# Reload of the parked residual into SBUF for the run-of-three output add, and the semaphore count that guards it

A Trainium2 kernel in raw Bass, reviewed for correctness before it was run.

## The reference

~~~python
import numpy as np
import jax
import jax.numpy as jnp
def _softmax(x, axis=-1):
    return jax.nn.softmax(x, axis=axis)
def _gelu(x):
    return jax.nn.gelu(x, approximate=True)
def _silu(x):
    return jax.nn.silu(x)
def _sigmoid(x):
    return jax.nn.sigmoid(x)
def _layernorm(x, axis=-1, eps=1e-05):
    m = jnp.mean(x, axis=axis, keepdims=True)
    v = jnp.var(x, axis=axis, keepdims=True)
    return (x - m) / jnp.sqrt(v + eps)
def _scatter_add(tgt, idx, src, axis=0):
    return tgt.at[idx].add(src)
def _segment_sum(src, seg, n):
    return jax.ops.segment_sum(src, seg, n)
kernel_name = 'mk_audio_tower_d1_tok_audfeat512_r4_6cce78'
def setup_inputs(seed: int=0):
    np.random.seed(seed)
    _w = jnp.asarray
    def _rec_inputs():
        import jax
        import jax.numpy as jnp
        _rk = jax.random.key(seed)
        x = -7.10856e-05 + 0.999911 * jax.random.normal(jax.random.fold_in(_rk, 1), (64, 750, 128), jnp.float32)
        return x
    x = _rec_inputs()
    def _L0_tok_setup():
        import jax, jax.numpy as jnp
        import numpy as np
        import math
        B, T, D = (32, 1024, 128)
        P, S = (16, 8)
        E = 128
        def _compute_patch_pad(T, P, S):
            if T <= 0:
                return 0
            if T < P:
                return P - T
            n_patches = math.ceil((T - P) / S) + 1
            return max(0, (n_patches - 1) * S + P - T)
        key = jax.random.key(seed)
        k1, k2, k3 = jax.random.split(key, 3)
        x = jax.random.normal(k1, (B, T, D), dtype=jnp.float32)
        bound = 1.0 / math.sqrt(P * D)
        W = jax.random.uniform(k2, (E, P * D), dtype=jnp.float32, minval=-bound, maxval=bound)
        b = jax.random.uniform(k3, (E,), dtype=jnp.float32, minval=-bound, maxval=bound)
        return {'x': x, 'W': W, 'b': b}
    _L0_tok_all = _L0_tok_setup()
    _L0_tok_in = {k: v for k, v in _L0_tok_all.items() if k in ('W', 'b')}
    del _L0_tok_all
    def _L0_attn_setup():
        import jax, jax.numpy as jnp
        import numpy as np
        import math
        DIM = 128
        HEADS = 8
        DIM_HEAD = 64
        INNER = HEADS * DIM_HEAD
        B = 2
        N = 512
        def _alibi_slopes(heads):
            def pow2(n):
                start = 2 ** (-2 ** (-(math.log2(n) - 3)))
                return [start * start ** i for i in range(n)]
            if math.log2(heads).is_integer():
                return pow2(heads)
            cp2 = 2 ** math.floor(math.log2(heads))
            return pow2(cp2) + pow2(2 * cp2)[0::2][:heads - cp2]
        def _proj(xp, w1, wd):
            y = jnp.einsum('ed,bdn->ben', w1, xp)
            y = wd[None, :, 0:1] * y[..., :-2] + wd[None, :, 1:2] * y[..., 1:-1] + wd[None, :, 2:3] * y[..., 2:]
            return y
        def _split_heads(y, b, n):
            return y.reshape(b, HEADS, DIM_HEAD, n).transpose(0, 1, 3, 2)
        key = jax.random.key(seed)
        ks = jax.random.split(key, 9)
        s = 0.02
        return {'x': jax.random.normal(ks[0], (B, N, DIM), dtype=jnp.float32), 'gamma': jnp.ones((DIM,), jnp.float32), 'beta': jnp.zeros((DIM,), jnp.float32), 'wq1': jax.random.normal(ks[1], (INNER, DIM), jnp.float32) * s, 'wqd': jax.random.normal(ks[2], (INNER, 3), jnp.float32) * s, 'wk1': jax.random.normal(ks[3], (INNER, DIM), jnp.float32) * s, 'wkd': jax.random.normal(ks[4], (INNER, 3), jnp.float32) * s, 'wv1': jax.random.normal(ks[5], (INNER, DIM), jnp.float32) * s, 'wvd': jax.random.normal(ks[6], (INNER, 3), jnp.float32) * s, 'wout': jax.random.normal(ks[7], (DIM, INNER), jnp.float32) * s}
    _L0_attn_all = _L0_attn_setup()
    _L0_attn_in = {k: v for k, v in _L0_attn_all.items() if k in ('gamma', 'beta', 'wq1', 'wqd', 'wk1', 'wkd', 'wv1', 'wvd', 'wout')}
    del _L0_attn_all
    def _L0_ffn_setup():
        import jax, jax.numpy as jnp
        import numpy as np
        TOP_K = 2
        key = jax.random.key(seed)
        k1, k2, k3, k4 = jax.random.split(key, 4)
        B, S, D, F, E = (4, 128, 128, 512, 16)
        hidden_states = jax.random.normal(k1, (B, S, D), dtype=jnp.float32)
        gate_weight = jax.random.normal(k2, (E, D), dtype=jnp.float32) * 0.02
        w1 = jax.random.normal(k3, (E, F, D), dtype=jnp.float32) * 0.02
        w2 = jax.random.normal(k4, (E, D, F), dtype=jnp.float32) * 0.02
        return {'hidden_states': hidden_states, 'gate_weight': gate_weight, 'w1': w1, 'w2': w2}
    _L0_ffn_all = _L0_ffn_setup()
    _L0_ffn_in = {k: v for k, v in _L0_ffn_all.items() if k in ('gate_weight', 'w1', 'w2')}
    del _L0_ffn_all
    return {'x': x, 'L0_tok_W': _L0_tok_in['W'], 'L0_tok_b': _L0_tok_in['b'], 'L0_attn_gamma': _L0_attn_in['gamma'], 'L0_attn_beta': _L0_attn_in['beta'], 'L0_attn_wq1': _L0_attn_in['wq1'], 'L0_attn_wqd': _L0_attn_in['wqd'], 'L0_attn_wk1': _L0_attn_in['wk1'], 'L0_attn_wkd': _L0_attn_in['wkd'], 'L0_attn_wv1': _L0_attn_in['wv1'], 'L0_attn_wvd': _L0_attn_in['wvd'], 'L0_attn_wout': _L0_attn_in['wout'], 'L0_ffn_gate_weight': _L0_ffn_in['gate_weight'], 'L0_ffn_w1': _L0_ffn_in['w1'], 'L0_ffn_w2': _L0_ffn_in['w2']}
def reference(x, L0_tok_W, L0_tok_b, L0_attn_gamma, L0_attn_beta, L0_attn_wq1, L0_attn_wqd, L0_attn_wk1, L0_attn_wkd, L0_attn_wv1, L0_attn_wvd, L0_attn_wout, L0_ffn_gate_weight, L0_ffn_w1, L0_ffn_w2):
    import jax
    import jax.numpy as jnp
    def _L0_tok_ref(x, W, b):
        import jax, jax.numpy as jnp
        import numpy as np
        import math
        B, T, D = (32, 1024, 128)
        P, S = (16, 8)
        E = 128
        def _compute_patch_pad(T, P, S):
            if T <= 0:
                return 0
            if T < P:
                return P - T
            n_patches = math.ceil((T - P) / S) + 1
            return max(0, (n_patches - 1) * S + P - T)
        Bx, Tx, Dx = x.shape
        pad = _compute_patch_pad(Tx, P, S)
        if pad > 0:
            x = jnp.pad(x, ((0, 0), (0, pad), (0, 0)))
        T_pad = x.shape[1]
        Np = (T_pad - P) // S + 1
        idx = jnp.arange(Np)[:, None] * S + jnp.arange(P)[None, :]
        patches = x[:, idx, :]
        Wr = W.reshape(E, Dx, P)
        tokens = jnp.einsum('bnpd,edp->bne', patches, Wr) + b
        return tokens
    def _L0_attn_ref(x, gamma, beta, wq1, wqd, wk1, wkd, wv1, wvd, wout):
        import jax, jax.numpy as jnp
        import numpy as np
        import math
        DIM = 128
        HEADS = 8
        DIM_HEAD = 64
        INNER = HEADS * DIM_HEAD
        B = 2
        N = 512
        def _alibi_slopes(heads):
            def pow2(n):
                start = 2 ** (-2 ** (-(math.log2(n) - 3)))
                return [start * start ** i for i in range(n)]
            if math.log2(heads).is_integer():
                return pow2(heads)
            cp2 = 2 ** math.floor(math.log2(heads))
            return pow2(cp2) + pow2(2 * cp2)[0::2][:heads - cp2]
        def _proj(xp, w1, wd):
            y = jnp.einsum('ed,bdn->ben', w1, xp)
            y = wd[None, :, 0:1] * y[..., :-2] + wd[None, :, 1:2] * y[..., 1:-1] + wd[None, :, 2:3] * y[..., 2:]
            return y
        def _split_heads(y, b, n):
            return y.reshape(b, HEADS, DIM_HEAD, n).transpose(0, 1, 3, 2)
        b, n, d = x.shape
        scale = DIM_HEAD ** (-0.5)
        mu = jnp.mean(x, axis=-1, keepdims=True)
        var = jnp.var(x, axis=-1, keepdims=True)
        xn = (x - mu) / jnp.sqrt(var + 1e-05) * gamma + beta
        xp = jnp.pad(xn.transpose(0, 2, 1), ((0, 0), (0, 0), (2, 0)))
        q = _split_heads(_proj(xp, wq1, wqd), b, n) * scale
        k = _split_heads(_proj(xp, wk1, wkd), b, n)
        v = _split_heads(_proj(xp, wv1, wvd), b, n)
        sim = jnp.einsum('bhid,bhjd->bhij', q, k)
        slopes = jnp.asarray(_alibi_slopes(HEADS), dtype=sim.dtype)
        idx = jnp.arange(n)
        bias = -jnp.abs(idx[None, :] - idx[:, None]).astype(sim.dtype)
        sim = sim + bias[None, None] * slopes[None, :, None, None]
        causal = jnp.triu(jnp.ones((n, n), bool), 1)
        sim = jnp.where(causal[None, None], -jnp.finfo(sim.dtype).max, sim)
        attn = jax.nn.softmax(sim, axis=-1)
        out = jnp.einsum('bhij,bhjd->bhid', attn, v)
        out = out.transpose(0, 2, 1, 3).reshape(b, n, INNER)
        return out @ wout.T
    def _L0_ffn_ref(hidden_states, gate_weight, w1, w2):
        import jax, jax.numpy as jnp
        import numpy as np
        TOP_K = 2
        B, S, D = hidden_states.shape
        E = gate_weight.shape[0]
        x = hidden_states.reshape(-1, D)
        gate_logits = x @ gate_weight.T
        top_vals, top_idx = jax.lax.top_k(gate_logits, TOP_K)
        routing_w = jax.nn.softmax(top_vals, axis=-1)
        mask = jnp.any(top_idx[:, :, None] == jnp.arange(E)[None, None, :], axis=1)
        h = jax.nn.silu(jnp.einsum('td,efd->tef', x, w1))
        counts = jnp.sum(mask, axis=0)
        h_sum = jnp.einsum('tef,te->ef', h, mask.astype(h.dtype))
        h_mean = h_sum / jnp.maximum(counts, 1)[:, None].astype(h.dtype)
        y_mean = jnp.einsum('ef,edf->ed', h_mean, w2)
        y_mean = jnp.where((counts > 0)[:, None], y_mean, 0.0)
        out = jnp.einsum('tk,tkd->td', routing_w, y_mean[top_idx])
        return out.reshape(B, S, D)
    h = _L0_tok_ref(x, L0_tok_W, L0_tok_b)
    h = h + _L0_attn_ref(_layernorm(h, axis=-1), L0_attn_gamma, L0_attn_beta, L0_attn_wq1, L0_attn_wqd, L0_attn_wk1, L0_attn_wkd, L0_attn_wv1, L0_attn_wvd, L0_attn_wout)
    h = h + _L0_ffn_ref(_layernorm(h, axis=-1), L0_ffn_gate_weight, L0_ffn_w1, L0_ffn_w2)
    return h
_drawn_inputs = setup_inputs
def setup_inputs(seed=0):
    import zlib
    import numpy as np
    out = dict(_drawn_inputs(seed))
    spreads = {'L0_attn_gamma': (1.0, 0.6), 'L0_attn_beta': (0.0, 0.8)}
    factors = {'L0_attn_wq1': 8.0,
     'L0_attn_wqd': 8.0,
     'L0_attn_wk1': 8.0,
     'L0_attn_wkd': 8.0,
     'L0_attn_wv1': 8.0,
     'L0_attn_wvd': 8.0,
     'L0_attn_wout': 8.0,
     'L0_ffn_gate_weight': 4.966,
     'L0_ffn_w1': 6.077,
     'L0_ffn_w2': 4.783}
    for name, (base, spread) in spreads.items():
        noise = np.random.default_rng([zlib.crc32(name.encode()), seed]).standard_normal(out[name].shape)
        drawn = base * np.exp(spread * noise) if base else spread * noise
        out[name] = jnp.asarray(drawn.astype(out[name].dtype))
    for name, factor in factors.items():
        out[name] = (out[name] * factor).astype(out[name].dtype)
    return out
~~~

## The kernel before

This version read memory that it had not written, or went out of bounds:

~~~text
RuntimeError: Attempt to read data for sbuf tensor resid (id: 51) accessed memory that's partially uninitialized
~~~

Parts that the change does not touch are left out, as marked.

~~~python
from contextlib import ExitStack
import concourse.bass as bass
from concourse import mybir
F32 = mybir.dt.float32
F32R = mybir.dt.float32r
BF16 = mybir.dt.bfloat16
I32 = mybir.dt.int32
U32 = mybir.dt.uint32
ALU = mybir.AluOpType
ACT = mybir.ActivationFunctionType
AXX = mybir.AxisListType.X
B, T, D = 64, 750, 128
P, S = 16, 8
NT = 93
MR = NT + 1
H, DH = 8, 64
E, F = 16, 512
EPS = 1e-5
GB = 4
NG = B // GB
GM = GB * MR
PIECE = 2 * GM
NPIECE = NG * GB
GT = GB * NT
QB = H * DH // 128
NBLK = 3 * QB
CAP = B * NT + 128
ROWS = E * CAP + 128
NTILE = (2 * B * NT + E * 127) // 128
FB = F // 128
ROUND, QUAD = 12, 4
FULL_AFTER = 11
EARLY = 36
NRE = 24
W1P = E * F // (2 * GB)
ESTRIDE = 32
FIRST = 8
EINV = 0.36787944117144233
C_IOTA, C_BASE, C_TILE, C_BLK, C_REP, C_END = 0, E, 2 * E, 2 * E + 1, 2 * E + 1 + GB, 2 * E + 1 + GB + 128
def build(nc, x, w_tok, b_tok, gamma, beta, wq, wk, wv, cq, ck, cv, w_out, w_gate, w1, w2,
          c_ident, c_bias, c_tri, c_misc, out):
    rows = nc.dram_tensor("expert_rows", [ROWS, D], F32, kind="Internal").ap()
    parked = nc.dram_tensor("parked", [B, NT, D], F32, kind="Internal").ap()
    ctx = ExitStack()
    with ctx:
        def sb(name, shape, dt=F32):
            return ctx.enter_context(nc.sbuf_tensor(name, shape, dt))
        def sem(name):
            return ctx.enter_context(nc.semaphore(name))
        with ExitStack() as phase0:
            first_raw = {q: phase0.enter_context(nc.sbuf_tensor(f"x_first_raw{q}", [D, PIECE], F32)) for q in range(2, FIRST)}
            first_pair = {q: [phase0.enter_context(nc.sbuf_tensor(f"x_first_{part}{q}", [D, PIECE + 2], F32R))
                              for part in ("hi", "lo")] for q in range(2, FIRST)}
        w1s = sb("w1s", [D, E * F])
        mean = sb("mean", [128, FB, E * ESTRIDE])
        rwT = sb("rwT", [128, NG * NT])
        vrow = [sb(f"vrow{u}", [NT, H, DH]) for u in range(2)]
        hn = [sb(f"hn{u}", [NT, GB, D]) for u in range(2)]
# ... lines 59 to 77 left out
        tokT = sb("tokT", [D, GT])
        resid_all = sb("resid", [128, B * D])
        resid = resid_all[:NT, :]
        RUN = 3
        PARTS = NT // RUN
        resid3 = resid_all[:, 0:NG * RUN * D].rearrange("p (g c) -> p g c", g=NG)
        stat = sb("stat", [NT, GB, 6])
        mv = sb("mv", [NT, GB, 2])
# ... lines 86 to 114 left out
        slot = [sb(f"slot{u}", [NT, 2 * GB], I32) for u in range(2)]
        rw = sb("rw", [NT, GB, ESTRIDE])
        cnt = sb("cnt", [128, E])
        cnti = sb("cnti", [128, E], I32)
# ... lines 119 to 126 left out
        NR, NX, NO = 6, 4, 8
        DOWN_COLS = 128 // ESTRIDE
        AHEAD = 3
# ... lines 130 to 134 left out
        NA = len(act_e)
# ... lines 136 to 139 left out
        with ExitStack() as phase1:
            def split_sb(name, shape):
                return tuple(phase1.enter_context(nc.sbuf_tensor(f"{name}_{part}", shape, F32R)) for part in ("hi", "lo"))
            x_hi, x_lo = zip(*(split_sb(f"x{u}", [D, PIECE + 2]) for u in range(2)))
            x_raw = [phase1.enter_context(nc.sbuf_tensor(f"x_raw{u}", [D, PIECE], F32)) for u in range(2)]
# ... lines 145 to 155 left out
        psTP = ctx.enter_context(nc.psum_tensor("psTP", [128, 4, 512], F32))
        psSO = ctx.enter_context(nc.psum_tensor("psSO", [128, 4, 512], F32))
# ... lines 158 to 171 left out
        def sums(t):
            if not isinstance(t, int) or t <= NG:
                return psS[:NT, :, 4 * NT:4 * NT + 4], psS[:NT, :, 4 * NT + 4:4 * NT + 8]
            bank = psTok if t == NG + 1 else psP[0]
            return tuple(bank[:NT, at:at + 8].rearrange("p (a h) -> p a h", a=2) for at in (496, 504))
        psOut = [ps4[:, k, 0:RUN * D] for ps4 in (psTP, psSO) for k in range(4)]
        psX = [psS[:, 0, :], psS[:, 1, :], psV, psTok]
        psUp = [psO[:, 0, :], psO[:, 1, :], psP[0], psP[1]]
# ... lines 180 to 228 left out
        mean_zero, mix_mm, out_add = sem("mean_zero"), sem("mix_mm"), sem("out_add")
        parked_out, parked_in = sem("parked_out"), sem("parked_in")
        out_done = [sem(f"out_done{p}") for p in range(2)]
        ACT_PIECES = {(0, 0): (2, 3), (0, 1): (4,), (0, 2): (5,), (0, 3): (6,), (1, 0): (7,), (1, 1): (), (1, 2): ()}
        POOL_PIECES = {**ACT_PIECES, (0, 0): (1, 2), (0, 1): (3, 4)}
# ... lines 234 to 263 left out
        class Stage:
            def more(self, t, s):
                return not isinstance(t, int) or t * GB + s + 1 < NPIECE
            def __init__(self, on):
                self.tok, self.norm, self.proj, self.attn, self.gate, self.scat = on
                self.last = self.gate
        def stages(t):
            return Stage([0 <= t - k < NG for k in range(6)])
        WARM = 22
        FULL = Stage([True] * 6)
        LOOP_FROM, LOOP_PAIRS = 6, (NG - 8) // 2
        LAST_T = NG + 4
        def run(eng, step):
            for t in range(LOOP_FROM):
                step(t, t % 2, stages(t))
            with eng.Fori(0, LOOP_PAIRS) as r:
                for t in range(LOOP_FROM, LOOP_FROM + 2):
                    step(r * 2 + t, t % 2, FULL)
            for t in range(LOOP_FROM + 2 * LOOP_PAIRS, LAST_T + 1):
                step(t, t % 2, stages(t))
        def fetch_tiles(eng, first):
            eng.wait_ge(table_ready, 1)
            for u in range(2):
                eng.wait_ge(scattered[u], 16 * B)
            eng.wait_ge(zero_tile_out, 16)
            eng.wait_ge(tails_out, 16 * E)
            def fetch(i, k):
                start = eng.value_load(tab[0:1, bass.ds(i, 1)], min_val=0, max_val=E * CAP)
                wait(eng, xs_tr, i - (NR - 1))
                eng.dma_start(xs[k][:, :], rows[bass.ds(start, 128), :]).then_inc(xs_in[k], 16)
            for k in range(first, NR, 2):
                fetch(EARLY + k, k)
            with eng.Fori(EARLY // NR + 1, NTILE // NR) as r:
                for k in range(first, NR, 2):
                    fetch(r * NR + k, k)
        def fetch_early(eng, first, count):
            if first == 0:
                eng.wait_ge(early_table, 1)
                for u in range(2):
                    eng.wait_ge(scattered[u], 16 * 2 * GB * ((FULL_AFTER + 1 - u) // 2))
            for i in range(first, first + count):
                start = eng.value_load(tab_e[0:1, i:i + 1], min_val=0, max_val=E * CAP)
                wait(eng, xs_tr, i - (NRE - 1))
                eng.dma_start(xsE[i % NRE][:, :], rows[bass.ds(start, 128), :]).then_inc(xs_early[i % NRE], 16)
        BY_ACT = (1, 3, 6, 8, 11)
        def copies(k):
            return k % ROUND in BY_ACT
        def run_tiles(eng, body, last=None):
            for k in range(ROUND):
                body(EARLY // ROUND, k)
            with eng.Fori(EARLY // ROUND + 1, NTILE // ROUND - 1) as r:
                for k in range(ROUND):
                    body(r, k)
            if last:
                last()
            for k in range(ROUND):
                body(NTILE // ROUND - 1, k)
        def exists(i):
            return not isinstance(i, int) or i < NTILE
        def expert(eng, copy, i, k, done):
            table = tab_e if isinstance(i, int) and i < EARLY else tab
            at = eng.value_load(table[0:1, bass.ds(i + 128, 1)], min_val=0, max_val=(E - 1) * F)
            wait_apart(eng, up_mm, i - (NX - 1))
            copy(wtile[k % NX][:, :], w1s[:, bass.ds(at, F)]).then_inc(done, 1)
        def at(t, s, *slots):
            return isinstance(t, int) and (t - NG, s) in slots
        def late_slot(t, s):
            return at(t, s, (2, 0), (2, 1), (2, 2), (2, 3), (3, 0))
        LAST_QUADS = range(4, EARLY // QUAD)
        TABLE_QUAD = 4
        def copies_early(i):
            return i % ROUND in BY_ACT or 2 * QUAD <= i < 3 * QUAD
        ACT_EARLY = sum(copies_early(i) for i in range(EARLY))
        def tails(eng):
            for e in range(E):
                start = eng.value_load(taili[0:1, e:e + 1], min_val=0, max_val=E * CAP)
                eng.dma_start(rows[bass.ds(start, 128), :], zeros[:, :]).then_inc(tails_out, 16)
        def store(eng, part):
            for g in range(0, NG, 2):
                eng.wait_ge(out_add, g + 2)
                for b in (2 * part, 2 * part + 1):
                    eng.dma_start(by_runs(out, b)[:, g:g + 2, :],
                                  resid3[b * ESTRIDE:b * ESTRIDE + PARTS, g:g + 2, :]).then_inc(out_done[part], 16)
            eng.wait_ge(out_done[part], 16 * NG)
        def by_runs(dram, b):
            return dram.rearrange("(g b) (p r) d -> b p g (r d)", b=GB, r=RUN)[b]
        def park(eng, g):
            eng.wait_ge(res_add, (g + GB) * GB)
            eng.dma_start(parked[g * GB:(g + GB) * GB, :, :].rearrange("n t d -> t n d"),
                          resid[:, g * GB * D:(g + GB) * GB * D].rearrange("t (n d) -> t n d", d=D))\
                .then_inc(parked_out, 16)
        def unpark(eng):
            eng.wait_ge(parked_out, 16 * (NG // GB))
            for b in range(GB):
                eng.dma_start(resid3[b * ESTRIDE:b * ESTRIDE + PARTS, :, :], by_runs(parked, b)).then_inc(parked_in, 16)
        block = ctx.enter_context(nc.Block())
        @block.sync
        def _(sp):
            def load(q, u):
                sp.dma_start(x_raw[u][:, :], x[:, bass.ds(q * PIECE, PIECE)]).then_inc(x_in[u], 16)
            for u in range(2):
                load(u, u)
            for q in range(2, 4):
                sp.dma_start(raw(q), x[:, q * PIECE:(q + 1) * PIECE]).then_inc(x_first[q // 2], 16)
            for dst, src in ((btok[:, :], b_tok), (ident[:, :], c_ident), (gam[:, :], gamma), (bet[:, :], beta),
                             (misc[:, :], c_misc)):
                sp.dma_start(dst, src).then_inc(small_in, 16)
            def load_first(q):
                sp.dma_start(raw(q), x[:, q * PIECE:(q + 1) * PIECE]).then_inc(x_first[q // 2], 16)
            load_first(4)
            for dst, src in ((wqkv_raw[:, 0:QB, :], wq), (wqkv_raw[:, QB:2 * QB, :], wk), (wqkv_raw[:, 2 * QB:, :], wv),
                             (taps[:, 0:QB, :], cq), (taps[:, QB:2 * QB, :], ck), (taps[:, 2 * QB:, :], cv)):
                sp.dma_start(dst, src).then_inc(proj_w_in, 16)
            for q in range(5, FIRST):
                load_first(q)
            for q in range(FIRST, FIRST + 2):
                sp.wait_ge(x_lo_done, q - FIRST + 1)
                load(q, q % 2)
            for dst, src in ((bias32[:, :], c_bias), (tri32[:, :], c_tri), (wout[:, :, :], w_out), (wgate[:, :], w_gate)):
                sp.dma_start(dst, src).then_inc(attn_w_in, 16)
            with sp.Fori(FIRST // 2, NPIECE // 2 - 1) as r:
                for u in range(2):
                    sp.wait_ge(x_lo_done, r * 2 + (u + 1))
                    load(r * 2 + (u + 2), u)
            sp.wait_ge(tap_mm, NPIECE)
            sp.dma_start(w2s[0][:, :, :], w2[:, 0, :, :]).then_inc(late_w_in, 16)
            sp.wait_ge(zeros_ready, 1)
            sp.dma_start(rows[E * CAP:ROWS, :], zeros[:, :]).then_inc(zero_tile_out, 16)
            for g in range(0, NG - GB, GB):
                park(sp, g)
            fetch_early(sp, 0, NRE)
            sp.wait_ge(proj_mm, NG * NBLK)
            for j in range(1, FB):
                sp.dma_start(w2s[j][:, :, :], w2[:, j, :, :]).then_inc(late_w_in, 16)
            fetch_early(sp, NRE, EARLY - NRE)
            park(sp, NG - GB)
            sp.wait_ge(tail_ready, 1)
            tails(sp)
            fetch_tiles(sp, 0)
            store(sp, 0)
        @block.tensor
        def _(pe):
            def split_product(dst, w_hi, w_lo, x_hi, x_lo, start, stop):
                nc.tensor.matmul(dst, w_hi, x_hi, start=start, stop=False)
                nc.tensor.matmul(dst, w_hi, x_lo, start=False, stop=False)
                return nc.tensor.matmul(dst, w_lo, x_hi, start=False, stop=stop)
            def tok_taps(t, s, first, count):
                if first == 0:
                    pe.wait_ge(x_lo_done, t * GB + (s + 1))
                    if isinstance(t, int) and t == 0:
                        pe.wait_ge(wtok_lo_done, s + 1)
                        pe.wait_ge(pads_ready, 4 if s < 2 else 4 + 2 * len(first_pair))
                    if s == 0:
                        wait(pe, tok_evac, t)
                hi, lo = x_pair(t * GB + s, s % 2)
                for j in range(first, first + count):
                    at = (j // 2) * GM + j % 2
                    mm = split_product(psTok[:, 0:GM], wtok_hi[:, s, j, :], wtok_lo[:, s, j, :],
                                       hi[:, at:at + GM], lo[:, at:at + GM],
                                       start=(s == 0 and j == 0), stop=(s == GB - 1 and j == 3))
                if first + count == 4:
                    mm.then_inc(tap_mm, 1)
            def proj(t, u, f, k):
                if k == 0:
                    wait(pe, xnT_lo_done, t - 1)
                    if isinstance(t, int) and t == 2:
                        pe.wait_ge(wqkv_lo_done, 1)
                        pe.wait_ge(proj_w_in, 16 * 6)
                if k == 1 and f.norm:
                    wait(pe, res_evac, t)
                if k == 10 and f.norm:
                    wait(pe, xnT_evac, t)
                wait(pe, conv_done, (t - 2) * NBLK + (k - 1))
                split_product(psP[(k + 1) % 2][:, 0:GT], wqkv_hi[:, k, :], wqkv_lo[:, k, :], xnT_hi[u][:, :], xnT_lo[u][:, :],
                              start=True, stop=True).then_inc(proj_mm, 1)
            def weights_ready_early(i):
                by_act = sum(copies_early(q) for q in range(i + 1))
                if copies_early(i):
                    pe.wait_ge(w_act_ready, by_act)
                else:
                    pe.wait_ge(w_dve_ready, i + 1 - by_act)
            def weights_ready(r, k):
                by_act = sum(copies(q) for q in range(k + 1))
                r = r - EARLY // ROUND
                if copies(k):
                    pe.wait_ge(w_act_ready, r * len(BY_ACT) + (ACT_EARLY + by_act))
                else:
                    pe.wait_ge(w_dve_ready, r * (ROUND - len(BY_ACT)) + (EARLY - ACT_EARLY + k + 1 - by_act))
            def turn_quad(q):
                wait(pe, xs_evac, QUAD * q)
                for c in range(QUAD):
# ... lines 455 to 457 left out
            def up_quad(q, first, count):
                for c in range(first, first + count):
# ... lines 460 to 463 left out
                    if i < 2:
                        pe.wait_ge(conv_done, NG * NBLK)
                        pe.wait_ge(res_add, B - 1)
                    for j in range(FB):
# ... lines 468 to 470 left out
            def scores(t, u, s, n):
# ... lines 472 to 476 left out
                wait(pe, exp_done, n * 2)
                if not isinstance(t, int) or t <= NG or at(t, s, (1, 0)):
                    wait(pe, prob_ready, n)
                for a in range(2):
# ... lines 481 to 532 left out
            def step(t, u, f):
                for s in range(GB):
# ... lines 535 to 627 left out
                    if f.scat and s == 0:
                        wait(pe, rw_done, t - 4)
                        wait(pe, v_evac, n + 1 if f.attn else B)
                        nc.tensor.transpose(psRT, rw[:, :, :].rearrange("p b e -> p (b e)"),
                                            ident[:NT, :NT]).then_inc(rwT_tr, 1)
                    if isinstance(t, int) and t == NG and s == 1:
                        pe.wait_ge(early_tcol, 1)
                        for c in range(2):
# ... lines 636 to 659 left out
            for q in LAST_QUADS:
# ... lines 661 to 668 left out
                if q == TABLE_QUAD:
                    pe.wait_ge(tcol_ready, 1)
                    pe.wait_ge(rwT_evac, NG)
                    for c in range(2):
                        mm = nc.tensor.matmul(psV[0:1, c * 128:(c + 1) * 128], tcol[:, c:c + 1], ident[:, :],
# ... lines 674 to 690 left out
            for q in range(E // DOWN_COLS):
                for j in range(FB):
                    for c in range(DOWN_COLS):
                        e = q * DOWN_COLS + c
                        mm = nc.tensor.matmul(psTok[c * ESTRIDE:(c + 1) * ESTRIDE, 0:D],
                                              mean[:, j, e * ESTRIDE:(e + 1) * ESTRIDE], w2s[j][:, e, :],
                                              start=(q == 0 and j == 0), stop=(q == E // DOWN_COLS - 1 and j == FB - 1))
            mm.then_inc(down_mm, 1)
# ... lines 699 to 702 left out
            def mix(g, u):
                wait(pe, out_add, g - (NO - 1))
                for r in range(RUN):
                    for b in range(GB):
                        rows_b = slice(b * ESTRIDE, (b + 1) * ESTRIDE)
                        mm = nc.tensor.matmul(psOut[u][b * ESTRIDE:b * ESTRIDE + PARTS, r * D:(r + 1) * D],
                                              rwT[rows_b, g * NT + r:(g + 1) * NT:RUN],
                                              ymix[rows_b, :], start=True, stop=True)
                mm.then_inc(mix_mm, 1)
            for g in range(NG):
                mix(g, g % NO)
        @block.scalar
        def _(ac):
# ... lines 716 to 768 left out
            def step(t, u, f):
                for s in range(GB):
# ... lines 771 to 842 left out
                    if at(t, s, (2, 3)):
                        ac.wait_ge(early_table, 1)
                        ac.wait_ge(expert_w_in, 16 * 2 * GB)
                        ac.wait_ge(v_tr, (NG - 1) * GB)
                        ac.wait_ge(s_mm, (NG - 1) * GB)
                    if f.norm and s == 3:
                        wait(ac, xnT_evac, t)
# ... lines 850 to 905 left out
        def _(dve):
# ... lines 907 to 982 left out
            def first_weights():
                dve.wait_ge(expert_w_in, 16 * 2 * GB)
                dve.wait_ge(v_tr, (NG - 1) * GB)
                for k in range(NX):
                    if not copies_early(k):
# ... lines 988 to 994 left out
            def step(t, u, f):
                for s in range(GB):
# ... lines 997 to 1060 left out
                    if at(t, s, (2, 1)):
                        first_weights()
                    if isinstance(t, int) and t == NG - 1:
                        early_piece(s)
                    if isinstance(t, int) and t == NG and s == 2:
                        dve.wait_ge(early_mm, 1)
                        nc.vector.tensor_copy(tab_e[:, :], psTok[0:1, 0:2 * 128]).then_inc(early_table, 1)
# ... lines 1068 to 1088 left out
                    nc.vector.tensor_reduce(mask[:, :], hot[:, :, :].rearrange("p (k b) e -> p (b e) k", k=2), AXX, ALU.add)\
                        .then_inc(mask_done, 1)
            def rank(g, u):
                wait(dve, rank_mm, g + 1)
                was = base[u]
                nc.vector.tensor_tensor(psRank.rearrange("p (b e) -> p b e", e=E),
                                        psRank.rearrange("p (b e) -> p b e", e=E),
                                        was[:NT, :].unsqueeze(1).broadcast_to([NT, GB, E]), ALU.add)\
                    .then_inc(pos_done, 1)
                nc.vector.tensor_tensor(base[1 - u][:, :], was[:, :], psTot, ALU.add).then_inc(base_done, 1)
            def place(g, u):
                wait(dve, egap_done, g + 1)
                nc.vector.tensor_scalar(wden, egap[:, :], 1.0, None, ALU.add).then_inc(wden_done, 1)
                wait(dve, wden_done, g + 1)
                nc.vector.reciprocal(wts[:, 0, :], wden).then_inc(w0_done, 1)
                wait(dve, pos_done, g + 1)
                nc.vector.tensor_tensor(sel[:, :, :].rearrange("p (k b) e -> p k (b e)", k=2),
                                        hot[:, :, :].rearrange("p (k b) e -> p k (b e)", k=2),
                                        psRank.unsqueeze(1).broadcast_to([NT, 2, GB * E]), ALU.mult)\
                    .then_inc(sel_done, 1)
                wait(dve, w0_done, g + 1)
                nc.vector.tensor_tensor(wts[:, 1, :], egap[:, :], wts[:, 0, :], ALU.mult).then_inc(w1_done, 1)
                wait(dve, sel_done, g + 1)
                nc.vector.tensor_reduce(slotf, sel[:, :, :], AXX, ALU.add).then_inc(slotf_done, 1)
                wait(dve, w1_done, g + 1)
                nc.vector.tensor_tensor(wsel[:, :, :], hot[:, :, :],
                                        wts.rearrange("p k b -> p (k b)").unsqueeze(2)
                                        .broadcast_to([NT, 2 * GB, E]), ALU.mult).then_inc(wsel_done, 1)
                wait(dve, slotf_done, g + 1)
                nc.vector.tensor_copy(slot[u][:, :], slotf).then_inc(slot_done, 1)
                wait(dve, wsel_done, g + 1)
                wait(dve, rwT_evac, g)
                nc.vector.tensor_reduce(rw[:, :, 0:E], wsel[:, :, :].rearrange("p (k b) e -> p b e k", k=2), AXX, ALU.add)\
                    .then_inc(rw_done, 1)
                wait(dve, base_done, g + 1)
            run(dve, step)
            steps = [0]
            def link(ins):
                steps[0] += 1
                ins.then_inc(dve_step, 1)
                dve.wait_ge(dve_step, steps[0])
            last = base[NG % 2]
            nc.vector.tensor_copy(taili[:, :], last[0:1, :]).then_inc(tail_ready, 1)
            sum_quad(2, 1, 3)
            link(nc.vector.tensor_tensor(cnt[:, :], last[:, :], misc[:, C_BASE:C_BASE + E], ALU.subtract))
            link(nc.vector.tensor_scalar(cnti[:, :], cnt[:, :], 127.0, None, ALU.add))
            link(nc.vector.tensor_scalar(cntt[:, :], cnti[:, :], 7, None, ALU.arith_shift_right))
            link(nc.vector.tensor_copy(ntl[:, :], cntt[:, :]))
            link(nc.vector.tensor_tensor(ntl[:, :], ntl[:, :], used_e[:, :], ALU.subtract))
            link(nc.vector.tensor_tensor_scan(tend[:, :], ones_e[:, :], ntl[:, :], float(EARLY), ALU.mult, ALU.add))
            link(nc.vector.tensor_scalar(past[:, :], tend[:, :], misc[:, C_TILE:C_TILE + 1], None, ALU.is_le))
            link(nc.vector.tensor_reduce(tcol[:, 3:4], past[:, :], AXX, ALU.add))
            link(nc.vector.tensor_tensor(pastt[:, :], past[:, :], tend[:, :], ALU.mult))
            link(nc.vector.tensor_reduce(tcol[:, 4:5], pastt[:, :], AXX, ALU.max))
            link(nc.vector.tensor_scalar(tcol[:, 4:5], tcol[:, 4:5], float(EARLY), None, ALU.max))
            sum_quad(3)
            link(nc.vector.tensor_scalar(tcol[:, 2:3], tcol[:, 3:4], float(E - 1), None, ALU.min))
            link(nc.vector.tensor_scalar(tcol[:, 1:2], tcol[:, 2:3], float(F), None, ALU.mult))
            link(nc.vector.tensor_tensor(tcol[:, 7:8], tcol[:, 2:3], tcol_e[:, 5:6], ALU.add))
            link(nc.vector.tensor_scalar(owner[:, :], misc[:, C_IOTA:C_IOTA + E], tcol[:, 7:8], None, ALU.is_equal))
            link(nc.vector.tensor_tensor(mine[:, :], owner[:, :], used_e[:, :], ALU.mult))
            link(nc.vector.tensor_reduce(tcol[:, 6:7], mine[:, :], AXX, ALU.add))
            link(nc.vector.tensor_tensor(tcol[:, 6:7], tcol[:, 6:7], misc[:, C_TILE:C_TILE + 1], ALU.add))
            link(nc.vector.tensor_tensor(tcol[:, 6:7], tcol[:, 6:7], tcol[:, 4:5], ALU.subtract))
            link(nc.vector.tensor_scalar(tcol[:, 5:6], tcol[:, 3:4], float(E), 128.0, ALU.is_lt, ALU.mult))
            link(nc.vector.tensor_tensor(tcol[:, 6:7], tcol[:, 6:7], tcol[:, 5:6], ALU.mult))
            link(nc.vector.tensor_scalar(tcol[:, 0:1], tcol[:, 3:4], float(CAP), tcol[:, 6:7], ALU.mult, ALU.add))
            nc.vector.tensor_scalar(invc[:, :], cnt[:, :], 1.0, None, ALU.max).then_inc(tcol_ready, 1)
            dve.wait_ge(tcol_ready, 1)
            link(nc.vector.reciprocal(invc[:, :], invc[:, :]))
            sum_quad(TABLE_QUAD)
            dve.wait_ge(table_mm, 1)
            nc.vector.tensor_copy(tab[:, :], psV[0:1, 0:2 * 128]).then_inc(table_ready, 1)
            dve.wait_ge(table_ready, 1)
            for q in range(TABLE_QUAD + 1, EARLY // QUAD):
                sum_quad(q)
                if q == EARLY // QUAD - 2:
                    nc.vector.memset(mean[:, :, :], 0.0).then_inc(mean_zero, 1)
            def tile(r, k):
                i = r * ROUND + k
                tile_total(i, act[k % NX])
                if exists(i + NX) and not copies(k + NX):
                    expert(dve, nc.vector.tensor_copy, i + NX, k + NX, w_dve_ready)
            run_tiles(dve, tile)
            dve.wait_ge(part_tr, 1)
            nc.vector.tensor_copy(partT[:NTILE, :], psTok[:NTILE, :]).then_inc(part_evac, 1)
            dve.wait_ge(sum_mm, 1)
            dve.wait_ge(mean_zero, 1)
            nc.vector.tensor_tensor(mean[:, :, 0:E * ESTRIDE:ESTRIDE + 1], psV[:, 0:FB * E].rearrange("p (j e) -> p j e", e=E),
                                    invc[:, :].unsqueeze(1).broadcast_to([128, FB, E]), ALU.mult)\
                .then_inc(mean_ready, 1)
            dve.wait_ge(down_mm, 1)
            nc.vector.tensor_copy(ysb[:, :], psTok[:, 0:D]).then_inc(y_evac, 1)
            dve.wait_ge(y_rep, 1)
            nc.vector.tensor_copy(ymix[:, :], psV[:, 128:256]).then_inc(ymix_ready, 1)
            dve.wait_ge(parked_in, 16 * GB)
            for g in range(NG):
                dve.wait_ge(mix_mm, g + 1)
                nc.vector.tensor_tensor(resid3[:, g, :], psOut[g % NO], resid3[:, g, :], ALU.add).then_inc(out_add, 1)
        @block.gpsimd
        def _(pool):
            def low(q, u):
                pool.wait_ge(x_hi_done, q + 1)
                src = x_raw[u][:, :] if raw(q) is None else raw(q)
                hi, lo = x_pair(q, u)
                nc.gpsimd.tensor_tensor(lo[:, 0:PIECE], src, hi[:, 0:PIECE].bitcast(F32), ALU.subtract)\
                    .then_inc(x_lo_done, 1)
            def constants():
                pool.wait_ge(small_in, 16 * 5)
                pool.wait_ge(attn_w_in, 16 * 4)
                nc.gpsimd.tensor_copy(bias[:, :, :].rearrange("p a n -> p (a n)"), bias32[:, :]).then_inc(bias_cast, 1)
                nc.gpsimd.tensor_copy(ident16[:, :], ident[:, :]).then_inc(bias_cast, 1)
                nc.gpsimd.tensor_copy(tri[:, :], tri32[:, :]).then_inc(bias_cast, 1)
                nc.gpsimd.memset(ones16[:, :], 1.0).then_inc(bias_cast, 1)
            nc.gpsimd.memset(half[:, :], -0.5).then_inc(half_ready, 1)
            nc.gpsimd.memset(einv[:, :], EINV).then_inc(half_ready, 1)
            pool.wait_ge(half_ready, 2)
            low(0, 0)
            def token_norm(t):
                wait_apart(pool, ln_mv, t)
                nc.gpsimd.tensor_scalar(veps[:, :], mv[:, :, 1], 1.0 + EPS, EPS * EPS, ALU.mult, ALU.add)\
                    .then_inc(ln_veps, 1)
                nc.gpsimd.tensor_scalar(nmean[:, :], mv[:, :, 0], -1.0, 0.0, ALU.mult, ALU.add)\
                    .then_inc(ln_nmean, 1)
                wait(pool, ln_veps, t)
                nc.gpsimd.tensor_tensor(rstd[:, :], veps[:, :], half[:, :], ALU.pow).then_inc(ln_rstd, 1)
                wait(pool, ln_rstd, t)
                wait(pool, ln_nmean, t)
                nc.gpsimd.tensor_tensor(shift[:, :], nmean[:, :], rstd[:, :], ALU.mult).then_inc(ln_shift, 1)
            def step(t, u, f):
                for s in range(GB):
                    if f.scat and not f.gate and s == 0:
                        scatter(t - 5, u, 0, 2 * GB)
                    if f.scat and f.gate and not f.attn and s == 0:
                        scatter(t - 5, u, 0, 2)
                    if f.norm and s == 2 and ln_slot(t) == 2:
                        token_norm(t)
                    if isinstance(t, int) and (t, s) in POOL_PIECES:
                        for piece in POOL_PIECES[t, s]:
                            low(piece, piece % 2)
                    elif f.tok and f.more(t, s):
                        low(t * GB + (s + 1), (s + 1) % 2)
                    if isinstance(t, int) and t == 2 and s == 0:
                        constants()
                    if f.norm and s == 1 and ln_slot(t) == 1:
                        token_norm(t)
                    if isinstance(t, int) and 4 <= t <= 5:
                        c = (t - 4) * GB + s
                        pool.wait_ge(x_lo_done, FIRST)
                        pool.wait_ge(tap_mm, FIRST)
                        nc.gpsimd.dma_start(w1s[:, c * W1P:(c + 1) * W1P], w1[:, c * W1P:(c + 1) * W1P])\
                            .then_inc(expert_w_in, 16)
                    if f.norm and s == 3:
                        wait(pool, xnT_hi_done, t)
                        nc.gpsimd.tensor_tensor(xnT_lo[1 - u][:, :], xnT[:, :], xnT_hi[1 - u][:, :].bitcast(F32), ALU.subtract)\
                            .then_inc(xnT_lo_done, 1)
                    if f.gate and s == 1:
                        wait_apart(pool, ln2_mv, t - 3)
                        nc.gpsimd.tensor_scalar(veps2[:, :], mv2[:, :, 1], 1.0, EPS, ALU.mult, ALU.add)\
                            .then_inc(ln2_veps, 1)
                        nc.gpsimd.tensor_scalar(nmean2[:, :], mv2[:, :, 0], -1.0, 0.0, ALU.mult, ALU.add)\
                            .then_inc(ln2_nmean, 1)
                        wait(pool, ln2_veps, t - 3)
                        nc.gpsimd.tensor_tensor(rstd2[:, :], veps2[:, :], half[:, :], ALU.pow).then_inc(ln2_rstd, 1)
                        wait(pool, ln2_rstd, t - 3)
                        wait(pool, ln2_nmean, t - 3)
                        nc.gpsimd.tensor_tensor(shift2[:, :], nmean2[:, :], rstd2[:, :], ALU.mult).then_inc(ln2_shift, 1)
                    if f.scat and f.attn:
                        scatter(t - 5, u, 2 * s, 2)
                    if f.scat and f.gate and not f.attn and s == 1:
                        scatter(t - 5, u, 2, 3)
                    if at(t, s, (3, 3)):
                        pool.wait_ge(gap_done, NG)
                        nc.gpsimd.tensor_tensor(egap[:, :], einv[:, :], gap[:, :], ALU.pow).then_inc(egap_done, 1)
                        scatter(t - 5, u, 5, 3)
            def scatter(g, u, first, count):
                if first == 0:
                    wait_apart(pool, slot_done, g + 1)
                for c in range(first, first + count):
                    nc.gpsimd.indirect_dma_start(
                        rows, bass.IndirectOffsetOnAxis(slot[1 - u][:, c:c + 1], 0), hn[1 - u][:, c % GB, :], None)\
                        .then_inc(scattered[1 - u], 16)
            run(pool, step)
            fetch_tiles(pool, 1)
    return nc
def kernel(**inputs):
    import numpy as np
    import concourse.bacc as bacc
    from concourse.bass_utils import run_bass_kernel_spmd
    x = np.asarray(inputs["x"])
    padded = np.zeros((B, MR * S, D), x.dtype)
# ... lines 1280 to 1291 left out
    misc[:, C_TILE] = np.arange(128)
    misc[:, C_BLK:C_BLK + GB] = np.arange(128)[:, None] // ESTRIDE == np.arange(GB)
    misc[:, C_REP:C_REP + 128] = np.arange(128)[None, :] % ESTRIDE == np.arange(128)[:, None] % ESTRIDE
    data = {
        "x": padded.reshape(NG, GB, MR, S, D).transpose(4, 0, 3, 1, 2).reshape(D, B * S * MR),
        "w_tok": w("L0_tok_W").reshape(D, D, 2, GB, 2).transpose(1, 3, 4, 2, 0).reshape(D, GB, 4, D),
        "b_tok": w("L0_tok_b").reshape(D, 1),
# ... lines 1299 to 1313 left out
    for name, a in data.items():
        a = np.ascontiguousarray(a)
        arrays[f"in_{name}"] = a
        args.append(nc.dram_tensor(f"in_{name}", a.shape, mybir.dt.from_np(a.dtype), kind="ExternalInput").ap())
    args.append(nc.dram_tensor("out_0", (B, NT, D), F32, kind="ExternalOutput").ap())
# ... lines 1319 to 1322 left out
~~~

## The change

The last stage keeps the residual in a layout of four 32-partition blocks, each with 31 partitions holding three consecutive tokens, so that one 128-partition VectorE add per group finishes the output. The reload from `parked` fills only the 31 live partitions of each block. Two extra one-row DMAs now give partitions 95 and 127 finite data from `parked`, and VectorE waits for all six reload DMAs before it starts the adds.

~~~diff
--- before.py
+++ after.py
@@ -355,8 +355,11 @@
         def unpark(eng):
             eng.wait_ge(parked_out, 16 * (NG // GB))
             for b in range(GB):
                 eng.dma_start(resid3[b * ESTRIDE:b * ESTRIDE + PARTS, :, :], by_runs(parked, b)).then_inc(parked_in, 16)
+            filler = parked.rearrange("n t d -> (n t d)")[0:NG * RUN * D].rearrange("(o c) -> o c", o=1)
+            for p in (3 * ESTRIDE - 1, 4 * ESTRIDE - 1):
+                eng.dma_start(resid_all[p:p + 1, 0:NG * RUN * D], filler).then_inc(parked_in, 16)
         block = ctx.enter_context(nc.Block())
         @block.sync
         def _(sp):
             def load(q, u):
@@ -1180,9 +1183,9 @@
             dve.wait_ge(down_mm, 1)
             nc.vector.tensor_copy(ysb[:, :], psTok[:, 0:D]).then_inc(y_evac, 1)
             dve.wait_ge(y_rep, 1)
             nc.vector.tensor_copy(ymix[:, :], psV[:, 128:256]).then_inc(ymix_ready, 1)
-            dve.wait_ge(parked_in, 16 * GB)
+            dve.wait_ge(parked_in, 16 * (GB + 2))
             for g in range(NG):
                 dve.wait_ge(mix_mm, g + 1)
                 nc.vector.tensor_tensor(resid3[:, g, :], psOut[g % NO], resid3[:, g, :], ALU.add).then_inc(out_add, 1)
         @block.gpsimd
~~~

## The check

The check is the build for the chip, then a run in the instruction-level simulator with its race detector on. The run must end, and the outputs must be finite and agree with the reference within bounds. The ways it can end:

A. it passes
B. a data race: two accesses to the same memory (SBUF, PSUM or DRAM) that nothing orders, a PSUM bank conflict among them
C. a semaphore race: a wait that different increments can meet, or an increment or clear that is not ordered with a wait and can change what the wait sees
D. deadlock or hang: instructions wait on each other for ever, whether the build finds the cycle, the simulator stops, or the run times out
E. NaN or inf turns up in an output or on the way
F. wrong values: finite, but they differ from the reference by more than the check allows
G. a read of memory that was never written or still holds another tile's data, or an access out of bounds
H. the build refuses the kernel: no space, an operand or instruction that the hardware rules do not allow, or a check of the builder such as low-precision accumulation
I. the chip stops the program with an error

## The review, before the run

**Initialisation of `resid`.** The final add reads `resid3[:, g, :]` on all 128 partitions, columns 0 to 6143 (16 × 3 × 128).
- `unpark` writes `b * ESTRIDE` to `b * ESTRIDE + 30`, which is 0–30, 32–62, 64–94 and 96–126. That leaves 31, 63, 95 and 127.
- Partitions 31 and 63 lie inside `resid = resid_all[:NT, :]` with `NT = 93`, so the residual phase wrote them across all 8192 columns.
- Partitions 95 and 127 were written by nothing, which fits the reported "partially uninitialized" read.
- The new loop runs over `3 * ESTRIDE - 1` = 95 and `4 * ESTRIDE - 1` = 127 and covers columns `0:NG * RUN * D`, exactly the range read. No gap remains.

**Source of the filler.** `parked` is [64, 93, 128]. Its flattened first 6144 elements are 48 token rows of batch entry 0, which `park(sp, 0)` writes. `unpark` first waits for `parked_out` at 16 × 4 = 64, the total of the four parks (g = 0, 4, 8, 12). The data is therefore written and finite. Source and destination are both [1, 6144], contiguous and float32, 24 KiB, which is an ordinary DMA row.

**Semaphore count.** `parked_in` now receives 4 + 2 DMAs × 16 = 96, and the wait is `16 * (GB + 2)` = 96. Waiting for the full total leaves no partial sum that another completion could fill. Stores wait on `out_add`, not on `parked_in`.

**Overlap of the new writes.** Rows 95 and 127 are disjoint from all four reload blocks, from each other and from `resid[:NT]`. The only other access is VectorE's in-place add, which follows the wait. Parks read `resid` before the reload, ordered by `parked_out`.

**PSUM side of the add.** `mix` writes only 31 partitions per quadrant, so `psOut` rows 31, 63, 95 and 127 hold older data. All eight banks served earlier as `psX` or `psUp`. Their 128×128 blocks, four to a bank, should have left every row of columns 0–383 finite, though part of that code is not shown. Those rows are never stored.

The three `start=True` writes per quadrant use separate columns and never accumulate. The Trainium skill's PSUM page says such a start clears bits, not data, so the earlier columns survive.

**Banks in flight.** `mix` waits on `out_add` at g − 7, so a bank is rewritten only after its add. VectorE reads bank g % 8 after `mix_mm` reaches g + 1, while TensorE works in other banks.

**Layout.** `by_runs` maps token 3p + r to partition p and column block r. `rwT[..., r::3]` yields 31 columns for each r. The reload, mix and store agree on [31, ·, 384]. `store` issues 8 × 2 DMAs per part, 256 = `16 * NG`.

**Expert rows.** `mean` is non-zero only in column e of expert e's 32-column block, and `C_REP` sums the four quadrants, so `ymix[b*32+e]` is expert e's output. Numerics are unchanged by the filler.

**Build.** No SBUF is added. The flatten, slice and split of a contiguous DRAM access pattern is plain.

**Deadlock.** The two DMAs add no new wait to the issuing engine. VectorE's higher threshold is met without depending on any VectorE instruction behind that wait.

**Least trusted place.** The call to `unpark` is not shown. It is absent from the sync and GpSimd blocks, so ScalarE most likely issues it. Its only wait is `parked_out`, which follows `res_add` reaching 64. That alone does not order the second layer norm's last reads of `resid` before the reload. A call after or late in the tile loop would be ordered, since those tiles need every `scattered` increment. The change does not move this call, and the earlier run apparently got as far as the adds without a complaint there.

Chances: A 84%, B 5%, C 1%, D 1%, E 1%, F 3%, G 3%, H 2%, I 0%.

Forecast: A

## The result

The version read memory that it had not written, or went out of bounds.

~~~text
RuntimeError: Attempt to read data for psum tensor psTP (id: 1) accessed memory that's partially uninitialized
~~~

## The repair

A later version passed the same check. Against the failing version:

~~~diff
--- before.py
+++ after.py
@@ -47,19 +47,19 @@
             return ctx.enter_context(nc.sbuf_tensor(name, shape, dt))
         def sem(name):
             return ctx.enter_context(nc.semaphore(name))
         with ExitStack() as phase0:
             first_raw = {q: phase0.enter_context(nc.sbuf_tensor(f"x_first_raw{q}", [D, PIECE], F32)) for q in range(2, FIRST)}
             first_pair = {q: [phase0.enter_context(nc.sbuf_tensor(f"x_first_{part}{q}", [D, PIECE + 2], F32R))
                               for part in ("hi", "lo")] for q in range(2, FIRST)}
         w1s = sb("w1s", [D, E * F])
         mean = sb("mean", [128, FB, E * ESTRIDE])
-        rwT = sb("rwT", [128, NG * NT])
+        rwT = sb("rwT", [128, NG * NT + 3])
         vrow = [sb(f"vrow{u}", [NT, H, DH]) for u in range(2)]
         hn = [sb(f"hn{u}", [NT, GB, D]) for u in range(2)]
         hnT = sb("hnT", [D, GT])
         hot = sb("hot", [NT, 2 * GB, E])
         sel = sb("sel", [NT, 2 * GB, E])
         wsel = sb("wsel", [NT, 2 * GB, E])
         btok = sb("btok", [D, 1])
         gam = sb("gam", [D, 1])
         bet = sb("bet", [D, 1])
@@ -697,25 +697,26 @@
                         e = q * DOWN_COLS + c
                         mm = nc.tensor.matmul(psTok[c * ESTRIDE:(c + 1) * ESTRIDE, 0:D],
                                               mean[:, j, e * ESTRIDE:(e + 1) * ESTRIDE], w2s[j][:, e, :],
                                               start=(q == 0 and j == 0), stop=(q == E // DOWN_COLS - 1 and j == FB - 1))
             mm.then_inc(down_mm, 1)
             pe.wait_ge(y_evac, 1)
             nc.tensor.matmul(psV[:, 128:256], misc[:, C_REP:C_REP + 128], ysb[:, :], start=True,
                              stop=True).then_inc(y_rep, 1)
             pe.wait_ge(ymix_ready, 1)
+            pe.wait_ge(rwzero_ready, 2)
             def mix(g, u):
                 wait(pe, out_add, g - (NO - 1))
                 for r in range(RUN):
                     for b in range(GB):
                         rows_b = slice(b * ESTRIDE, (b + 1) * ESTRIDE)
-                        mm = nc.tensor.matmul(psOut[u][b * ESTRIDE:b * ESTRIDE + PARTS, r * D:(r + 1) * D],
-                                              rwT[rows_b, g * NT + r:(g + 1) * NT:RUN],
+                        mm = nc.tensor.matmul(psOut[u][rows_b, r * D:(r + 1) * D],
+                                              rwT[rows_b, g * NT + r:g * NT + r + ESTRIDE * RUN - RUN + 1:RUN],
                                               ymix[rows_b, :], start=True, stop=True)
                 mm.then_inc(mix_mm, 1)
             for g in range(NG):
                 mix(g, g % NO)
         @block.scalar
         def _(ac):
             for s in range(GB):
                 ac.dma_start(wtok_raw[:, s, :, :], w_tok[:, s, :, :]).then_inc(tok_w_in[s], 16)
             def high(q, u):
@@ -1119,18 +1120,19 @@
                                         .broadcast_to([NT, 2 * GB, E]), ALU.mult).then_inc(wsel_done, 1)
                 wait(dve, slotf_done, g + 1)
                 nc.vector.tensor_copy(slot[u][:, :], slotf).then_inc(slot_done, 1)
                 wait(dve, wsel_done, g + 1)
                 wait(dve, rwT_evac, g)
                 nc.vector.tensor_reduce(rw[:, :, 0:E], wsel[:, :, :].rearrange("p (k b) e -> p b e k", k=2), AXX, ALU.add)\
                     .then_inc(rw_done, 1)
                 wait(dve, base_done, g + 1)
             run(dve, step)
+            nc.vector.memset(rwT[:, NG * NT:], 0.0).then_inc(rwzero_ready, 1)
             steps = [0]
             def link(ins):
                 steps[0] += 1
                 ins.then_inc(dve_step, 1)
                 dve.wait_ge(dve_step, steps[0])
             last = base[NG % 2]
             nc.vector.tensor_copy(taili[:, :], last[0:1, :]).then_inc(tail_ready, 1)
             sum_quad(2, 1, 3)
             link(nc.vector.tensor_tensor(cnt[:, :], last[:, :], misc[:, C_BASE:C_BASE + E], ALU.subtract))
~~~

## Which parts matter

Each of these was run through the same check:

- the repair without its part at lines 706 to 706 (from `def mix(g, u):`) of the failing version: passed the check
- only the part of the repair at lines 706 to 706 (from `def mix(g, u):`) of the failing version: deadlocked ("DeadlockException: Deadlock detected! / simulate(): machine quiescent with 52 timeline(s) still parked — deadlock: /   core 0 I-10818: parked on SemWait { wait: SyncWait { sync_type: semaphore, id: 249, ant_name: Some("mix_mm"), wait_mode: sem_ge_imm, wait_value: Some(1), wait_reg: None }, receive_overhead_ns: 7 }")
- only the part of the repair at lines 711 to 712 (from `mm = nc.tensor.matmul(psOut[u][b * ESTRIDE:b * ESTRIDE + PARTS, r * D:`) of the failing version: was refused by the build ("IndexError: slice (Some(1395), Some(1489), Some(3)) for dimension 1 is out of range [0, 1488] for [128, 1488] /   line 1322, in kernel: build(nc, *args) /   line 407, in build: @block.tensor")
- only the part of the repair at lines 1128 to 1128 (from `steps = [0]`) of the failing version: was refused by the build ("AssertionError: Memset output 0 (rwT) has a count below 1 in its access pattern [[1488, 128], [1, 0]] ([step, count] per dimension): it is an empty slice. Skip the instruction when the slice is empty (on trn2 a count of 0 can hang the engine's next instruction) /   line 1323, in kernel: build(nc, *args) /   line 908, in build: @block.vector")
- the repair without its part at lines 56 to 56 (from `rwT = sb("rwT", [128, NG * NT])`) of the failing version: was refused by the build ("IndexError: slice (Some(1395), Some(1489), Some(3)) for dimension 1 is out of range [0, 1488] for [128, 1488] /   line 1324, in kernel: build(nc, *args) /   line 407, in build: @block.tensor")
- the repair without its part at lines 1128 to 1128 (from `steps = [0]`) of the failing version: deadlocked ("DeadlockException: Deadlock detected! / simulate(): machine quiescent with 52 timeline(s) still parked — deadlock: /   core 0 I-10818: parked on SemWait { wait: SyncWait { sync_type: semaphore, id: 249, ant_name: Some("mix_mm"), wait_mode: sem_ge_imm, wait_value: Some(1), wait_reg: None }, receive_overhead_ns: 7 }")

## Why

**The fault.** The final add reads more PSUM rows than `mix` writes. In the failing version `mix` writes `psOut[u][b * ESTRIDE:b * ESTRIDE + PARTS, r * D:(r + 1) * D]`. With `PARTS = NT // RUN = 31` that covers rows 0–30, 32–62, 64–94 and 96–126, columns 0–383. VectorE then runs `nc.vector.tensor_tensor(resid3[:, g, :], psOut[g % NO], resid3[:, g, :], ALU.add)`, where `psOut` takes all 128 partitions. Rows 31, 63, 95 and 127 therefore hold only what earlier users of the bank left.

`psOut[0]` to `psOut[3]` are the four banks of `psTP`, so the adds for g = 0 to 3 are its first readers here. The message does not say which of them stopped.

**Which bytes were bare.** The evidence does not settle this, because the lines that divide `psTP` into banks are left out. By name, `psTok`, `psP` and `psV` belong to it. The shown accesses leave holes:
- `psTok[:, 0:GM]` reaches 4 × 94 = 376 columns, eight short of 384. `psTok[:NTILE, :]` stops at row 107. Nothing shown under that name writes row 127, columns 376–383.
- `psV[:, 0:FB*E]` is 64 columns and `psV[:, 128:256]` is another 128. Nothing shown under that name reaches rows 95 and 127 in columns 256–383. `psRT` and `psTot`, whose banks are not printed, may.

Cleared accumulate bits are an unlikely cause. The repaired `mix` still issues three `start=True` matmuls per bank and quadrant, and its add passes.

**The change under review.** The filler DMAs wrote the missing `resid` rows, and the complaint about `resid` is gone. The same add has a second operand with gaps at the same row positions. The `mix` lines did not change, so the gap was there before. That the `resid` message had been hiding it is an inference.

**What the repair does.** The output slice becomes `rows_b`, all 32 rows of each quadrant. The stationary operand becomes `rwT[rows_b, g * NT + r:g * NT + r + ESTRIDE * RUN - RUN + 1:RUN]`, which has 32 columns. Every PSUM element the add reads is then written by the same group's matmuls, whatever the bank held before. This makes the read defined rather than hiding it. Column 31 is `(g + 1) * NT + r`, the next group's weight, so the extra row is a finite value that `store` never sends out.

For g = 15 the last indices are 1488, 1489 and 1490, just past `NG * NT` = 1488. That is why `rwT` grows by 3. The new `mix` lines alone, and the repair without the wider `rwT`, were both refused with `(Some(1395), Some(1489), Some(3))` against `[0, 1488]`.

The memset zeroes the three new columns. Alone it was refused as an empty slice. Dropping the memset together with the wait was not run; the matmuls would then load columns that no shown line writes.

`pe.wait_ge(rwzero_ready, 2)` is not needed for this check: the repair without it passed. PE already waits on `ymix_ready`, which comes from a later instruction on the same VectorE queue as the memset.

**The deadlocked partial runs.** On PE the wait for 2 stands before the `mix` loop. On VectorE `dve.wait_ge(mix_mm, g + 1)` stands at the end of the queue. Without the memset's increment PE never passes its wait, so it issues no `mix`, and VectorE stays parked on `mix_mm` at 1. The other increment of `rwzero_ready` lies in lines left out.

The repair without its `mix` lines was not run. No other part of it writes `psTP`.

## On a chip

Probably only the checker objects. The four rows would carry stale PSUM values into their own partitions, and `store` sends only rows `b * ESTRIDE` to `b * ESTRIDE + PARTS - 1`. This rests on the code and on two pages of the Trainium skill: "PSUM — Partial Sum Buffer", by which PSUM keeps old data, and "VectorE: DVE Perf Modes", by which each partition lane is independent.

## The review in hindsight

The review found the right rows and then dismissed them: "Their 128×128 blocks, four to a bank, should have left every row of columns 0–383 finite, though part of that code is not shown."

"Four to a bank" was assumed.

Listing the shown accesses of `psTok` and `psV` on row 127 would have shown that the claim was open. `0:GM` is 376 columns and the add reads 384. `:NTILE` is 108 rows. The columns of `psV` from 256 up have no access under that name on that row in the printed code. The claim was not closed by a line of code, yet G got 3% and the least trusted place was given to the `unpark` call.

The review applied the right test to `resid`: every row the add reads needs a writer. For `psOut` it relied on history. The checks of the filler rows, the 96 increments and the store counts hold.

## What to carry to other kernels

When an uninitialised read is fixed on one operand of an instruction, check every other operand over the same rows and columns. If a read is to stay on all 128 partitions and its producer writes 31 of every 32, either widen the producer or name the earlier write that covers each spare row and column. Widening a strided slice moves its last index, so compute it for the last trip: here it reaches 1490 in a tensor of 1488 columns, and the build refused the first slice past the end.
